# A change to a kernel

A Trainium2 kernel in raw Bass. Each change is traced through the code before it is run; then its result is given, and at the end why.

## The inputs

From the reference program:

~~~python
kernel_name = 'mk_gnn_preln_d1_gnn_r32_f0fe2a'
~~~

The reference program's inputs, by name, type and shape:

~~~text
x: float32 [50000, 160]
src: int32 [25000]
dst: int32 [25000]
edge_attr_32: float32 [25000, 32]
node_vec1: float32 [50000, 1]
L0_gnn_W1: float32 [64, 8, 64]
L0_gnn_W2: float32 [32, 8, 64]
L0_gnn_W3: float32 [64, 8, 32]
L0_gnn_W4: float32 [32, 8, 32]
L0_gnn_Wm: float32 [160, 160]
L0_gnn_bm: float32 [160]
L0_gnn_Wu: float32 [320, 160]
L0_gnn_bu: float32 [160]
~~~

## The kernel

This version passes the check below. Parts that the changes do not touch are left out, as marked.

~~~python
import numpy as np
import concourse.bass as bass
from concourse import mybir
from contextlib import ExitStack
N_NODES, N_EDGES = 50000, 25000
D, DE = 160, 32
MUL0, MUL1, MB = 64, 32, 8
P = 128
EPS = 1e-5
RPP = 8
GROUP = P * RPP
NG = -(-N_NODES // GROUP)
TAIL_ROWS = N_NODES - (NG - 1) * GROUP
TAIL_P = TAIL_ROWS // RPP
TAIL_A = TAIL_P // 16 * 16
XS = 4
TPC = 4
CHUNK = TPC * P
NC = -(-N_EDGES // CHUNK)
E_PAD = NC * CHUNK
OUT_ROWS = N_NODES + P
C_S1 = 1.0 / np.sqrt(2.0) / np.sqrt(MUL0 * MB)
C_S2 = 1.0 / np.sqrt(2.0) / (np.sqrt(3.0) * np.sqrt(MUL1 * MB))
C_V1 = 1.0 / np.sqrt(2.0) / np.sqrt(MUL0 * MB)
C_V2 = 1.0 / np.sqrt(2.0) / np.sqrt(MUL1 * MB)
def gnn_program(nc, x, dst_cols, src_cols, src_rows, attr_t, w1, w2, w3, w4, wm_bm_t, wu_top_a, wu_top_b,
                wu_bot, eye, delta, earlier, spare, out):
    f32, i32 = mybir.dt.float32, mybir.dt.int32
    ALU, ACT = mybir.AluOpType, mybir.ActivationFunctionType
    ctx = ExitStack()
    def sb(name, shape, dt=f32):
        return ctx.enter_context(nc.sbuf_tensor(name, shape, dt))
    def sem(name):
        return ctx.enter_context(nc.semaphore(name))
    with ctx:
        bank = [ctx.enter_context(nc.psum_tensor(f"bank{i}", [P, 512], f32)) for i in range(8)]
        ident = sb("ident", [P, P])
        deltas = sb("deltas", [P, MUL1])
        before = sb("before", [P, P])
        spare_row = sb("spare_row", [P, 1])
        w1_raw, w1_sb = sb("w1_raw", [P, 4, MUL0]), sb("w1_sb", [P, 4, MUL0])
        w2_raw, w2_sb = sb("w2_raw", [P, 2, MUL0]), sb("w2_sb", [P, 2, MUL0])
        w3_raw, w3_sb = sb("w3_raw", [MUL0, 2, P]), sb("w3_sb", [MUL0, 2, P])
# ... lines 44 to 59 left out
        node_ln = (r0, r1, r2, rstd, nbias)
        dst_sb = sb("dst_sb", [P, 2, TPC], i32)
        src_sb = sb("src_sb", [P, 2, TPC], i32)
        src_f = sb("src_f", [P, TPC])
        src_row = sb("src_row", [P, 2, CHUNK], i32)
        attr = sb("attr", [P, 2, 8, CHUNK])
        xg = sb("xg", [P, 2, TPC, D])
# ... lines 67 to 69 left out
        hg = sb("hg", [P, 2, TPC, 5, 4, 32])
        xsT = sb("xsT", [MUL0, CHUNK])
        xv2 = sb("xv2", [P, CHUNK])
        p_xs = sb("p_xs", [P, 2, 2, CHUNK])
        p_v2 = sb("p_v2", [P, 3, 2, CHUNK])
        p_d = sb("p_d", [P, 3, 2, CHUNK])
        p_y = sb("p_y", [P, 2, 3, CHUNK])
        equal = sb("equal", [P, 2, TPC, P])
        scrap = sb("scrap", [P, TPC, P])
        n_before = sb("n_before", [P, TPC])
        to_spare = sb("to_spare", [P, TPC])
        shift = sb("shift", [P, TPC])
        row_f = sb("row_f", [P, 2, TPC])
        row_i = sb("row_i", [P, 2, TPC], i32)
        tp_s = sb("tp_s", [P, CHUNK])
        tp_v = sb("tp_v", [3 * MUL1 + 1, CHUNK])
        raw_msg = sb("raw_msg", [P, TPC, D])
        msg = sb("msg", [P, 2, TPC, D])
        zero_rows = sb("zero_rows", [P, D])
        w_in, w_in2 = sem("w_in"), sem("w_in2")
        wut_ready = sem("wut_ready")
# ... lines 91 to 105 left out
        front_full, taken = sem("front_full"), sem("taken")
        s_full, v_full, raw_full, msg_full = (sem(n) for n in ("s_full", "v_full", "raw_full", "msg_full"))
        xsT_ready, xv2_ready, s_ready, v_ready, raw_ready, msg_ready = (
            sem(n) for n in ("xsT_ready", "xv2_ready", "s_ready", "v_ready", "raw_ready", "msg_ready"))
        pool_d1, pool_d = sem("pool_d1"), sem("pool_d")
        eq_ready, eq_step, row_ready = sem("eq_ready"), sem("eq_step"), sem("row_ready")
        spare_in = sem("spare_in")
        added = sem("added")
        msg_free = sem("msg_free")
        passed_dve, passed_pool = sem("passed_dve"), sem("passed_pool")
        block = ctx.enter_context(nc.Block())
        def bcast(ap, shape):
            return ap.broadcast_to(shape)
        def hg_block(s, t, n):
            return hg[:, s, t, n].rearrange("p b a -> p (b a)")
        def hg_scalars(s, t):
            return hg[:, s, t].rearrange("p n b a -> p (n b a)")[:, 96:96 + P]
        def rows_of(dram, g):
            return dram[bass.ds(g * GROUP, GROUP), :].rearrange("(p r) d -> p r d", r=RPP)
        TB = (NG - 1) * GROUP
        def tail_of(dram, p0, p1):
            return dram[TB + p0 * RPP:TB + p1 * RPP, :].rearrange("(p r) d -> p r d", r=RPP)
        def newton(eng, ns, var, mean, s, std, ln, std_sem, value, step, step0, done):
            r0, r1, r2, rstd, nbias = ln
            eng.wait_ge(std_sem, value)
            nc.vector.reciprocal(r0[:], std[:]).then_inc(step, 1)
            eng.wait_ge(step, step0 + 1)
            ns.scalar_tensor_tensor(r1[:], var, EPS, r0[:], ALU.add, ALU.mult).then_inc(step, 1)
            eng.wait_ge(step, step0 + 2)
            ns.scalar_tensor_tensor(r2[:], r1[:], -0.5, r0[:], ALU.mult, ALU.mult).then_inc(step, 1)
            eng.wait_ge(step, step0 + 3)
            ns.scalar_tensor_tensor(rstd[:, s], r2[:], 1.5, r0[:], ALU.add, ALU.mult).then_inc(step, 1)
            eng.wait_ge(step, step0 + 4)
            ns.scalar_tensor_tensor(nbias[:, s], mean, -1.0, rstd[:, s], ALU.mult, ALU.mult).then_inc(done, 1)
        N_W, N_W2 = 3, 11
        @block.sync
        def _(sp):
            node_loads = [(ident[:], eye), (wut_a[:], wu_top_a), (wut_b[:], wu_top_b)]
            edge_loads = [
                (deltas[:], delta), (before[:], earlier), (spare_row[:], spare),
                (w1_raw[:], w1), (w2_raw[:], w2), (w3_raw[:], w3), (w4_raw[:], w4),
                (wmT_a[:], wm_bm_t[0:P, :]), (wmT_b[:], wm_bm_t[P:D, :]),
                (wub_a[:], wu_bot[0:P, :]), (wub_b[:], wu_bot[P:D, :]),
            ]
            assert len(node_loads) == N_W and len(edge_loads) == N_W2
            sp.dma_start(x_sb[:, 0], rows_of(x, 0)).then_inc(x_in[0], 16)
            for dst, src in node_loads:
                sp.dma_start(dst, src).then_inc(w_in, 16)
            for g in range(1, XS):
                sp.dma_start(x_sb[:, g], rows_of(x, g)).then_inc(x_in[g], 16)
            for dst, src in edge_loads:
                sp.dma_start(dst, src).then_inc(w_in2, 16)
            def edge_load(c, j, gathered=None, reused=True, paced=True):
                s, z = j % 2, (j + 1) % 2
                if gathered is not None:
                    sp.wait_ge(xg_in[z], gathered)
                    sp.dma_start(dst_sb[:, z], dst_cols[c + 1]).then_inc(dst_in[z], 16)
                if reused:
                    sp.wait_ge(row_ready, c - 1)
                sp.dma_start(src_sb[:, s], src_cols[c]).then_inc(src_in[s], 16)
                sp.dma_start(src_row[:, s], src_rows[c].partition_broadcast(P)).then_inc(src_in[s], 16)
                if reused:
                    sp.wait_ge(taken, 6 * (c - 1))
                    sp.wait_ge(pool_d, c - 1)
                for b in range(4):
                    if paced and b:
                        sp.wait_ge(added, 64 * (c - 3) + 16 * b + 16)
                    sp.dma_start(attr[32 * b:32 * b + 32, s], attr_t[c, b].partition_broadcast(32)).then_inc(attr_in[s], 16)
            for c in range(2):
                sp.dma_start(dst_sb[:, c], dst_cols[c]).then_inc(dst_in[c], 16)
            edge_load(0, 0, reused=False, paced=False)
            def store(g, j):
                sp.wait_ge(y_ready, (g + 1) * 4)
                sp.dma_start(rows_of(out, g), y_sb[:, j % 2]).then_inc(y_out[j % 2], 16)
            def load(g, j):
                sp.dma_start(x_sb[:, j % XS], rows_of(x, g)).then_inc(x_in[j % XS], 16)
            with sp.Fori(0, (NG - 5) // XS) as q:
                for j in range(XS):
                    store(q * XS + j, j)
                    load(q * XS + j + XS, j)
            for g in range(NG - 5, NG - 1):
                store(g, g)
                if g + XS == NG - 1:
                    sp.dma_start(x_sb[0:TAIL_A, g % XS], tail_of(x, 0, TAIL_A)).then_inc(x_in[g % XS], 16)
                    sp.dma_start(x_sb[TAIL_A:TAIL_P, g % XS], tail_of(x, TAIL_A, TAIL_P)).then_inc(x_in[g % XS], 16)
            sp.wait_ge(y_ready, NG * 4)
            s = (NG - 1) % 2
            sp.dma_start(tail_of(out, 0, TAIL_A), y_sb[0:TAIL_A, s]).then_inc(y_out[s], 16)
            sp.dma_start(tail_of(out, TAIL_A, TAIL_P), y_sb[TAIL_A:TAIL_P, s]).then_inc(y_out[s], 16)
            edge_load(1, 1, 64, reused=False, paced=False)
            edge_load(2, 2, 64, paced=False)
# ... lines 197 to 200 left out
            edge_load(NC - 1, NC - 1)
            sp.wait_ge(added, 16 * (1 + TPC * NC))
        @block.tensor
        def _(pe):
            pe.wait_ge(wut_ready, 2)
            def transpose_half(n, s, half):
                pe.wait_ge(h_ready, n + 1)
                ta, tb = bank[half], bank[2 + half]
                for pair in range(2):
                    h2 = hn[:, s, 2 * half + pair]
                    nc.tensor.transpose(ta[:, 2 * pair * P:2 * pair * P + P], h2[:, 0:P], ident[:])
                    nc.tensor.transpose(ta[:, 2 * pair * P + P:2 * pair * P + 2 * P], h2[:, 2 * P:3 * P], ident[:])
                    last = nc.tensor.transpose(tb[:, pair * P:pair * P + P], h2[:, P:2 * P], ident[:])
                last.then_inc(hT_full, 1)
            def update_half(n, half, first=False):
                pe.wait_ge(hT_ready, n + 1)
                for t in range(2):
                    if not first:
                        pe.wait_ge(y_ready, 2 * n + t - 3)
                    o = bank[4 + 2 * half + t]
                    for pair in range(2):
                        tt, k0 = 2 * pair + t, 64 * t
                        nc.tensor.matmul(o[:, pair * D:pair * D + D], hT_a[:, half, tt * P:tt * P + P], wut_a[:, t],
                                         start=(pair == 0), stop=False, skip_group_check=True)
                        last = nc.tensor.matmul(
                            o[:, pair * D:pair * D + D], hT_b[k0:k0 + 64, half, pair * P:pair * P + P],
                            wut_b[k0:k0 + 64, :], start=False, stop=(pair == 1), skip_group_check=True)
                    last.then_inc(out_full, 1)
            def node_group(g, j):
                transpose_half(2 * g, j % 2, 0)
                update_half(2 * g - 1, 1)
                transpose_half(2 * g + 1, j % 2, 1)
                update_half(2 * g, 0)
# ... lines 234 to 244 left out
            update_half(2 * NG - 1, 1)
            def front_x(s, pos, n):
                for t in range(TPC):
                    lhs = hg_scalars(s, t) if n is None else hg_block(s, t, n)
                    last = nc.tensor.transpose(bank[pos % 4][:, t * P:t * P + P], lhs, ident[:])
                last.then_inc(front_full, 1)
            def front_y(pos, j):
                nc.tensor.matmul(bank[pos % 4][:], w3_sb[:, j, :], xsT[:], start=True, stop=True).then_inc(front_full, 1)
            def scalars(w, n, p, first=False, last=False):
                for j in range(2):
                    mm = nc.tensor.matmul(bank[4][MUL0 * j:MUL0 * j + MUL0, :], w[:, n(j), :], p[:, j, :],
                                          start=first, stop=last)
                if last:
                    mm.then_inc(s_full, 1)
            def vectors(w, p, first=False, last=False):
                for i in range(3):
                    mm = nc.tensor.matmul(bank[5][MUL1 * i:MUL1 * i + MUL1, :], w, p(i), start=first, stop=last)
                return mm
            def messages(half):
                for u in range(2):
                    t = 2 * half + u
                    nc.tensor.matmul(bank[6][:, u * D:u * D + D], tp_s[:, t * P:t * P + P], wc_s[:],
                                     start=(u == 0), stop=False, skip_group_check=True)
                    mm = nc.tensor.matmul(bank[6][:, u * D:u * D + D], tp_v[:, t * P:t * P + P], wc_v[:],
                                          start=False, stop=(u == 1), skip_group_check=True)
                mm.then_inc(raw_full, 1)
            def merge(half, z):
                for u in range(2):
                    t = 2 * half + u
                    mm = nc.tensor.matmul(bank[7][:, u * D:u * D + D], equal[:, z, t, :], raw_msg[:, t, :],
                                          start=(u == 0), stop=(u == 1), skip_group_check=True)
                mm.then_inc(msg_full, 1)
            def combine_weights():
                for rows, o, p0 in ((slice(0, MUL0), bank[6], 0), (slice(0, MUL0), bank[6], MUL0),
                                    (slice(MUL0, D + 1), bank[7], 0)):
                    p1 = p0 + rows.stop - rows.start
                    nc.tensor.matmul(o[p0:p1, 0:D], wmT_a[:, rows], wub_a[:], start=True, stop=False)
                    nc.tensor.matmul(o[p0:p1, 0:D], wmT_b[:, rows], wub_b[:], start=False, stop=True).then_inc(wc_mm, 1)
            def edge_chunk(k, j, front=True, back=True):
                s, z = j % 2, (j + 1) % 2
                if front:
                    pe.wait_ge(g_h, k + 1)
                    if back:
                        pe.wait_ge(taken, 6 * k - 2)
                    front_x(s, 0, None)
                    if back:
                        pe.wait_ge(xv2_ready, k)
                        pe.wait_ge(taken, 6 * k - 1)
                    front_x(s, 1, 0)
                    front_x(s, 2, 1)
                if back:
                    pe.wait_ge(pool_d1, k)
                    scalars(w2_sb, lambda j: j, p_d[:, 2], last=True)
                if front:
                    if back:
                        pe.wait_ge(taken, 6 * k)
                    front_x(s, 3, 2)
                if not back:
                    pe.wait_ge(y_ready, 4 * NG)
                    pe.wait_ge(w_in2, 16 * N_W2)
                    combine_weights()
                    pe.wait_ge(w_ready, 4)
                if back:
                    pe.wait_ge(taken, 6 * k)
                    pe.wait_ge(pool_d, k)
                    pe.wait_ge(v_ready, k)
                    vectors(deltas[:], lambda i: p_y[:, 0, i], first=True)
                    vectors(deltas[:], lambda i: p_y[:, 1, i])
                    vectors(w4_sb[:, 0, :], lambda i: p_v2[:, i, 0])
                    vectors(w4_sb[:, 1, :], lambda i: p_v2[:, i, 1], last=True).then_inc(v_full, 1)
                if front:
                    pe.wait_ge(taken, 6 * k + 1)
                    pe.wait_ge(s_ready, k + 1)
                    scalars(w1_sb, lambda j: j, p_xs[:, 0], first=True)
                    pe.wait_ge(xsT_ready, k + 1)
                    front_x(s, 4, 3)
                    pe.wait_ge(taken, 6 * k + 2)
                    scalars(w1_sb, lambda j: 2 + j, p_xs[:, 1])
                    front_x(s, 5, 4)
                if back:
                    if not front or isinstance(k, int):
                        pe.wait_ge(w_ready, 7)
                    pe.wait_ge(s_ready, k + 1)
                    pe.wait_ge(v_ready, k + 1)
                    pe.wait_ge(raw_ready, 2 * k)
                    messages(0)
                if front:
                    front_y(6, 0)
                    pe.wait_ge(taken, 6 * k + 3)
                    scalars(w2_sb, lambda j: j, p_d[:, 0])
                if back:
                    pe.wait_ge(eq_ready, k)
                    pe.wait_ge(raw_ready, 2 * k + 1)
                    pe.wait_ge(msg_ready, 2 * k)
                    merge(0, z)
                    messages(1)
                if front:
                    front_y(7, 1)
                    pe.wait_ge(taken, 6 * k + 4)
                    scalars(w2_sb, lambda j: j, p_d[:, 1])
                if back:
                    pe.wait_ge(raw_ready, 2 * k + 2)
                    pe.wait_ge(msg_ready, 2 * k + 1)
                    merge(1, z)
            edge_chunk(0, 0, back=False)
# ... lines 350 to 356 left out
        def _(act):
            def node_sqrt(g):
                act.wait_ge(mv_ready, g + 1)
                nc.scalar.activation(std[:], mv[:, :, 1], ACT.Sqrt, bias=eps_ap[:]).then_inc(std_ready, 1)
            def node_norm(g, j, half):
                s = j % 2
                act.wait_ge(norm_ready, g + 1)
                for t in range(4 * half, 4 * half + 4):
                    at = 224 * (t % 2)
                    last = nc.scalar.activation(hn[:, s, t // 2, at:at + D], x_sb[:, j % XS, t], ACT.Relu,
                                                bias=nbias[:, s, t:t + 1], scale=rstd[:, s, t:t + 1])
                last.then_inc(h_ready, 1)
            def node_evac(n, half):
                act.wait_ge(hT_full, n + 1)
                nc.scalar.activation(hT_a[:, half], bank[half][:], ACT.Copy)
                nc.scalar.activation(hT_b[:, half], bank[2 + half][:, 0:256], ACT.Copy).then_inc(hT_ready, 1)
            def node_group(g, j, norm_next=True, sqrt_next=True):
                node_norm(g, j, 1)
                node_evac(2 * g, 0)
                if norm_next:
                    node_norm(g + 1, j + 1, 0)
                node_evac(2 * g + 1, 1)
                if sqrt_next:
                    node_sqrt(g + 2)
            act.wait_ge(prep, 1)
            node_sqrt(0)
            node_norm(0, 0, 0)
            node_sqrt(1)
            node_group(0, 0)
            act.wait_ge(w_in2, 16 * N_W2)
            nc.scalar.activation(w1_sb[:], w1_raw[:], ACT.Copy, scale=float(C_S1)).then_inc(w_ready, 1)
            nc.scalar.activation(w2_sb[:], w2_raw[:], ACT.Copy, scale=float(C_S2)).then_inc(w_ready, 1)
            nc.scalar.activation(w3_sb[:], w3_raw[:], ACT.Copy, scale=float(C_V1)).then_inc(w_ready, 1)
            nc.scalar.activation(w4_sb[:], w4_raw[:], ACT.Copy, scale=float(C_V2)).then_inc(w_ready, 1)
            with act.Fori(0, (NG - 5) // 4) as q:
                for j in range(1, 5):
# ... lines 393 to 395 left out
            def edge_sqrt(c):
                act.wait_ge(g_mv, c + 1)
                nc.scalar.activation(e_std[:], e_mv[:, :, 1], ACT.Sqrt, bias=eps_ap[:]).then_inc(g_std, 1)
            def edge_norm(c, j, tiles, free=True):
                s = j % 2
                if tiles[0] == 0:
                    act.wait_ge(g_norm, c + 1)
                    if free:
                        act.wait_ge(front_full, 8 * c - 10)
                for t in tiles:
                    norm = dict(bias=e_nbias[:, s, t:t + 1], scale=e_rstd[:, s, t:t + 1])
                    sc = xg[:, s, t, 0:MUL0].rearrange("p (n a) -> p n a", n=2)
                    vc = xg[:, s, t, MUL0:D].rearrange("p (a i) -> p i a", i=3)
                    nc.scalar.activation(hg[:, s, t, 0:2], sc.unsqueeze(2).broadcast_to([P, 2, 4, 32]), ACT.Relu, **norm)
                    last = nc.scalar.activation(hg[:, s, t, 2:5], vc.unsqueeze(2).broadcast_to([P, 3, 4, 32]), ACT.Relu, **norm)
                if t == TPC - 1:
                    last.then_inc(g_h, 1)
            def raw_out(k, half):
                act.wait_ge(raw_full, 2 * k - 1 + half)
                nc.scalar.activation(raw_msg[:, 2 * half:2 * half + 2],
                                     bank[6][:, 0:2 * D].rearrange("p (t d) -> p t d", t=2),
                                     ACT.Copy).then_inc(raw_ready, 1)
            def msg_out(k, z, half):
                act.wait_ge(msg_full, 2 * k - 1 + half)
                if half == 0:
                    act.wait_ge(msg_free, k)
                    act.wait_ge(row_ready, k)
                    nc.scalar.activation(row_i[:, z], row_f[:, z], ACT.Copy)
                nc.scalar.activation(
                    msg[:, z, 2 * half:2 * half + 2], bank[7][:, 0:2 * D].rearrange("p (t d) -> p t d", t=2),
                    ACT.Copy).then_inc(msg_ready, 1)
            def edge_chunk(k, j, front=True, back=True, ahead=True):
                s, z = j % 2, (j + 1) % 2
                if front:
                    act.wait_ge(front_full, 8 * k + 1)
                    nc.scalar.activation(xsT[:], bank[0][0:MUL0, :], ACT.Copy).then_inc(xsT_ready, 1)
                if not back:
                    act.wait_ge(wc_mm, 3)
                    nc.scalar.activation(wc_s[0:MUL0], bank[6][0:MUL0, 0:D], ACT.Copy).then_inc(w_ready, 1)
                    nc.scalar.activation(wc_s[MUL0:P], bank[6][MUL0:P, 0:D], ACT.Copy).then_inc(w_ready, 1)
                    nc.scalar.activation(wc_v[:], bank[7][0:3 * MUL1 + 1, 0:D], ACT.Copy).then_inc(w_ready, 1)
                if back:
                    act.wait_ge(s_full, k)
                    nc.scalar.activation(tp_s[:], bank[4][:], ACT.Copy).then_inc(s_ready, 1)
                if ahead:
                    edge_sqrt(k + 1)
                if back:
                    act.wait_ge(v_full, k)
                    nc.scalar.activation(tp_v[0:3 * MUL1], bank[5][0:3 * MUL1, :], ACT.Copy).then_inc(v_ready, 1)
                if ahead:
                    edge_norm(k + 1, j + 1, [0], free=back)
                if front:
                    act.wait_ge(front_full, 8 * k + 6)
                    if back:
                        act.wait_ge(pool_d, k)
                    nc.scalar.activation(xv2[:], bank[1][:], ACT.Copy).then_inc(xv2_ready, 1)
                if ahead:
                    edge_norm(k + 1, j + 1, [1], free=back)
                if back:
                    raw_out(k, 0)
                if ahead:
                    edge_norm(k + 1, j + 1, [2, 3], free=back)
                if back:
                    msg_out(k, z, 0)
                    raw_out(k, 1)
                    msg_out(k, z, 1)
# ... lines 462 to 476 left out
        def _(dve):
# ... lines 478 to 481 left out
            nc.vector.memset(pads[:, :, :, 1:32], 0.0)
            nc.vector.memset(pads[:, :, :, 0:1], 1.0).then_inc(prep, 1)
            def add_identity():
                dve.wait_ge(w_in, 16 * N_W)
                for o, one in ((wut_a[:, 0, 0:P], ident[:]), (wut_a[:, 1, D - P:D], ident[:]),
                               (wut_b[0:D - P, P:D], ident[0:D - P, 0:D - P]),
                               (wut_b[96:P, 0:32], ident[96:P, 96:P])):
                    last = nc.vector.tensor_tensor(o, o, one, ALU.add)
                last.then_inc(wut_ready, 2)
            def node_stats(g, j, arrived):
                s = j % 2
                dve.wait_ge(x_in[j % XS], arrived)
                for t in range(RPP):
                    last = nc.vector.bn_stats(bst[:, t], x_sb[:, j % XS, t])
                last.then_inc(stats_done, 1)
                dve.wait_ge(stats_done, g + 1)
                dve.sem_inc(passed_dve, 1)
                for t in range(RPP):
                    last = nc.vector.bn_aggr(mv[:, t], bst[:, t])
                last.then_inc(mv_ready, 1)
            def node_newton(g, j):
                newton(dve, nc.vector, mv[:, :, 1], mv[:, :, 0], j % 2, std, node_ln, std_ready, g + 1,
                       rstd_step, 4 * g, norm_ready)
            def node_add(g, j, half, y_free=None):
                s = j % 2
                if y_free is not None and half == 0:
                    dve.wait_ge(y_out[s], y_free)
                for b in range(2 * half, 2 * half + 2):
                    dve.wait_ge(out_full, 4 * g + b + 1)
                    r0_, r1_ = 4 * (b // 2) + b % 2, 4 * (b // 2) + 4
                    nc.vector.tensor_tensor(
                        y_sb[:, s, r0_:r1_:2], bank[4 + b][:, 0:2 * D].rearrange("p (t d) -> p t d", t=2),
                        x_sb[:, j % XS, r0_:r1_:2], ALU.add).then_inc(y_ready, 1)
            def node_group(g, j, arrived=None, y_free=None):
                if arrived is not None:
                    node_stats(g + 2, j + 2, arrived)
                node_add(g, j, 0, y_free)
                if arrived is not None:
                    node_newton(g + 2, j + 2)
                node_add(g, j, 1)
            def edge_stats(c, j, arrived):
                dve.wait_ge(xg_in[j % 2], arrived)
                for t in range(TPC):
                    last = nc.vector.bn_stats(e_bst[:, t], xg[:, j % 2, t])
                last.then_inc(g_stats, 1)
                dve.wait_ge(g_stats, c + 1)
                dve.sem_inc(passed_dve, 1)
                for t in range(TPC):
                    last = nc.vector.bn_aggr(e_mv[:, t], e_bst[:, t])
                last.then_inc(g_mv, 1)
            def edge_newton(c, j):
                newton(dve, nc.vector, e_mv[:, :, 1], e_mv[:, :, 0], j % 2, e_std, edge_ln, g_std, c + 1,
                       g_step, 4 * c, g_norm)
# ... lines 535 to 550 left out
                    edge_newton(0, 0)
            def times(o, pos, a):
                n = a.shape[1]
                return nc.vector.tensor_tensor(o, bank[pos % 4][:].unsqueeze(1).broadcast_to([P, n, CHUNK]), a, ALU.mult)
            def rows(k, s, arrived):
                dve.wait_ge(src_in[s], 2 * arrived)
                nc.vector.tensor_copy(src_f[:], src_sb[:, s]).then_inc(eq_step, 1)
                dve.wait_ge(eq_step, 4 * k + 1)
                for t in range(TPC):
                    nc.vector.scalar_tensor_tensor(
                        scrap[:, t], src_row[:, s, t * P:t * P + P], src_f[:, t:t + 1], before[:],
                        ALU.is_equal, ALU.mult, accum_out=n_before[:, t:t + 1])
                    last = nc.vector.tensor_scalar(equal[:, s, t], src_row[:, s, t * P:t * P + P], src_f[:, t:t + 1],
                                                   None, ALU.is_equal)
                last.then_inc(eq_ready, 1)
                nc.vector.tensor_scalar(to_spare[:], src_f[:], -1.0, spare_row[:], ALU.mult, ALU.add).then_inc(eq_step, 1)
                dve.wait_ge(eq_ready, k + 1)
                dve.wait_ge(eq_step, 4 * k + 2)
                nc.vector.scalar_tensor_tensor(shift[:], n_before[:], 0.5, to_spare[:], ALU.is_gt, ALU.mult).then_inc(eq_step, 2)
                dve.wait_ge(eq_step, 4 * k + 4)
                nc.vector.tensor_tensor(row_f[:, s], shift[:], src_f[:], ALU.add).then_inc(row_ready, 1)
            def edge_chunk(k, j, arrived, arrived2, prev=True, ahead=True):
                s = j % 2
                dve.wait_ge(attr_in[s], 4 * arrived)
                for h in range(2):
                    dve.wait_ge(front_full, 8 * k + 2 + h)
                    times(p_xs[:, h], 1 + h, attr[:, s, 0:2]).then_inc(taken, 1)
                if ahead:
                    edge_stats(k + 1, j + 1, arrived2)
                for i in range(2):
                    dve.wait_ge(front_full, 8 * k + 4 + i)
                    times(p_d[:, i], 3 + i, attr[:, s, 2 + 2 * i:4 + 2 * i])
                    if ahead and i == 0:
                        edge_newton(k + 1, j + 1)
                    if prev and i == 0:
                        dve.wait_ge(v_full, k)
                    times(p_v2[:, i], 3 + i, attr[:, s, 0:2]).then_inc(taken, 1)
                rows(k, s, arrived)
                for u in range(2):
                    dve.wait_ge(front_full, 8 * k + 7 + u)
                    times(p_y[:, u], 6 + u, attr[:, s, 2 + u:8:2]).then_inc(taken, 1)
            edge_chunk(0, 0, 16, 64, prev=False)
            with dve.Fori(0, (NC - 3) // 2) as m:
                edge_chunk(2 * m + 1, 1, 16 * m + 16, 64 * m + 128)
                edge_chunk(2 * m + 2, 2, 16 * m + 32, 64 * m + 128)
            n = NC // 2
            edge_chunk(NC - 2, NC - 2, 16 * n, 64 * n + 64)
            edge_chunk(NC - 1, NC - 1, 16 * n + 16, 0, ahead=False)
        @block.gpsimd
        def _(pool):
            pool.wait_ge(prep, 1)
            pool.sem_inc(msg_free, 2)
            pool.dma_start(out[N_NODES:OUT_ROWS, :], zero_rows[:]).then_inc(added, 16)
            def gather(s, t):
                nc.gpsimd.indirect_dma_start(
                    out=xg[:, s, t], out_offset=None, in_=x,
                    in_offset=bass.IndirectOffsetOnAxis(ap=dst_sb[:, s, t:t + 1], axis=0)).then_inc(xg_in[s], 16)
            def scatter(k2, s, t):
                if t == 0:
                    pool.wait_ge(msg_ready, 2 * k2 + 3)
                if t == 2:
                    pool.wait_ge(msg_ready, 2 * k2 + 4)
                pool.wait_ge(added, 64 * k2 + 16 * t + 16)
                pool.sem_inc(passed_pool, 1)
                nc.gpsimd.indirect_dma_start(
                    out=out, out_offset=bass.IndirectOffsetOnAxis(ap=row_i[:, s, t:t + 1], axis=0),
                    in_=msg[:, s, t], in_offset=None, compute_op=ALU.add).then_inc(added, 16)
            def product(o, s, n, done):
                nc.gpsimd.tensor_tensor(o, xv2[:].unsqueeze(1).broadcast_to([P, 2, CHUNK]),
                                        attr[:, s, n:n + 2], ALU.mult).then_inc(done, 1)
            def edge_chunk(k, j, arrived, arrived_attr, gathers=True, products=True, scatters=True):
                s = j % 2
                first = isinstance(k, int) and k == 0
                if scatters:
                    scatter(k - 2, s, 0)
                if gathers:
                    pool.wait_ge(dst_in[s], arrived)
                    pool.wait_ge(g_h, k + 1)
                    pool.sem_inc(passed_pool, 1)
                    gather(s, 0)
                    gather(s, 1)
                if scatters:
                    scatter(k - 2, s, 1)
                if gathers:
                    gather(s, 2)
                    gather(s, 3)
                if scatters:
                    scatter(k - 2, s, 2)
                if products:
                    pool.wait_ge(attr_in[s], arrived_attr)
                    pool.wait_ge(xv2_ready, k + 1)
                    product(p_d[:, 2], s, 6, pool_d1)
                if scatters:
                    scatter(k - 2, s, 3)
                if products:
                    if not first:
                        pool.wait_ge(v_full, k)
                    product(p_v2[:, 2], s, 0, pool_d)
                if scatters:
                    pool.wait_ge(added, 64 * k - 48)
                    pool.sem_inc(msg_free, 1)
            for s in range(2):
                pool.wait_ge(dst_in[s], 16)
                pool.sem_inc(passed_pool, 1)
                for t in range(TPC):
# ... lines 656 to 668 left out
def kernel(**inputs):
# ... lines 670 to 677 left out
    attr = _np.concatenate([get("edge_attr_32"), _np.zeros((pad, DE), _np.float32)])
# ... lines 679 to 684 left out
    eye = _np.eye(D, dtype=_np.float32)
    bu, none = get("L0_gnn_bu").reshape(1, D), _np.zeros((31, D), _np.float32)
    arrays = {
# ... lines 688 to 698 left out
        "wu_top_b": _np.concatenate([wu[P:D], bu, none, bu, none, wu[:32]]),
        "wu_bot": wu[D:], "eye": eye[:P, :P],
        "delta": _np.tile(eye[:MUL1, :MUL1], (4, 1)),
        "earlier": _np.tril(_np.ones((P, P), _np.float32), -1),
        "spare": (N_NODES + _np.arange(P, dtype=_np.float32)).reshape(P, 1),
    }
    nc = _bacc.Bacc("TRN2", target_bir_lowering=False, num_devices=1)
    args = {}
    for name, a in arrays.items():
        arrays[name] = a = _np.ascontiguousarray(a)
        args[name] = nc.dram_tensor(name, a.shape, _mybir.dt.from_np(a.dtype), kind="ExternalInput").ap()
    out = nc.dram_tensor("out", (OUT_ROWS, D), _mybir.dt.float32, kind="ExternalOutput").ap()
# ... lines 711 to 714 left out
~~~

## The check

Each version is built for the chip and then run in the instruction-level simulator with its race detector on. The run must end, and the outputs must be finite and agree with the reference within bounds. A version can fail by a data race, a semaphore race, a deadlock, NaN or inf, wrong values, a read of memory that it has not written, or a refusal by the build. The simulator fills memory that was never written with NaN and refuses most reads of bytes that still belong to an earlier tile.

## Change 1, to the kernel above

~~~diff
--- before.py
+++ after.py
@@ -24,7 +24,7 @@
 C_V1 = 1.0 / np.sqrt(2.0) / np.sqrt(MUL0 * MB)
 C_V2 = 1.0 / np.sqrt(2.0) / np.sqrt(MUL1 * MB)
 def gnn_program(nc, x, dst_cols, src_cols, src_rows, attr_t, w1, w2, w3, w4, wm_bm_t, wu_top_a, wu_top_b,
-                wu_bot, eye, delta, earlier, spare, out):
+                wu_bot, eye, delta, places, spare, out):
     f32, i32 = mybir.dt.float32, mybir.dt.int32
     ALU, ACT = mybir.AluOpType, mybir.ActivationFunctionType
     ctx = ExitStack()
@@ -36,7 +36,7 @@
         bank = [ctx.enter_context(nc.psum_tensor(f"bank{i}", [P, 512], f32)) for i in range(8)]
         ident = sb("ident", [P, P])
         deltas = sb("deltas", [P, MUL1])
-        before = sb("before", [P, P])
+        place = sb("place", [P, TPC + 1])
         spare_row = sb("spare_row", [P, 1])
         w1_raw, w1_sb = sb("w1_raw", [P, 4, MUL0]), sb("w1_sb", [P, 4, MUL0])
         w2_raw, w2_sb = sb("w2_raw", [P, 2, MUL0]), sb("w2_sb", [P, 2, MUL0])
@@ -60,7 +60,7 @@
         node_ln = (r0, r1, r2, rstd, nbias)
         dst_sb = sb("dst_sb", [P, 2, TPC], i32)
         src_sb = sb("src_sb", [P, 2, TPC], i32)
-        src_f = sb("src_f", [P, TPC])
+        src_f = sb("src_f", [P, 2, TPC])
         src_row = sb("src_row", [P, 2, CHUNK], i32)
         attr = sb("attr", [P, 2, 8, CHUNK])
         xg = sb("xg", [P, 2, TPC, D])
@@ -75,16 +75,13 @@
         p_d = sb("p_d", [P, 3, 2, CHUNK])
         p_y = sb("p_y", [P, 2, 3, CHUNK])
         equal = sb("equal", [P, 2, TPC, P])
-        scrap = sb("scrap", [P, TPC, P])
-        n_before = sb("n_before", [P, TPC])
-        to_spare = sb("to_spare", [P, TPC])
+        to_spare = sb("to_spare", [P, 2, TPC])
         shift = sb("shift", [P, TPC])
-        row_f = sb("row_f", [P, 2, TPC])
         row_i = sb("row_i", [P, 2, TPC], i32)
         tp_s = sb("tp_s", [P, CHUNK])
         tp_v = sb("tp_v", [3 * MUL1 + 1, CHUNK])
-        raw_msg = sb("raw_msg", [P, TPC, D])
-        msg = sb("msg", [P, 2, TPC, D])
+        raw_msg = sb("raw_msg", [P, TPC, D + 1])
+        msg = sb("msg", [P, 2, TPC, D + 1])
         zero_rows = sb("zero_rows", [P, D])
         w_in, w_in2 = sem("w_in"), sem("w_in2")
         wut_ready = sem("wut_ready")
@@ -108,7 +105,8 @@
         xsT_ready, xv2_ready, s_ready, v_ready, raw_ready, msg_ready = (
             sem(n) for n in ("xsT_ready", "xv2_ready", "s_ready", "v_ready", "raw_ready", "msg_ready"))
         pool_d1, pool_d = sem("pool_d1"), sem("pool_d")
-        eq_ready, eq_step, row_ready = sem("eq_ready"), sem("eq_step"), sem("row_ready")
+        eq_ready, eq_step, place_ready = sem("eq_ready"), sem("eq_step"), sem("place_ready")
+        row_step, row_ready = sem("row_step"), sem("row_ready")
         spare_in = sem("spare_in")
         added = sem("added")
         msg_free = sem("msg_free")
@@ -118,8 +116,6 @@
             return ap.broadcast_to(shape)
         def hg_block(s, t, n):
             return hg[:, s, t, n].rearrange("p b a -> p (b a)")
-        def hg_scalars(s, t):
-            return hg[:, s, t].rearrange("p n b a -> p (n b a)")[:, 96:96 + P]
         def rows_of(dram, g):
             return dram[bass.ds(g * GROUP, GROUP), :].rearrange("(p r) d -> p r d", r=RPP)
         TB = (NG - 1) * GROUP
@@ -142,7 +138,7 @@
         def _(sp):
             node_loads = [(ident[:], eye), (wut_a[:], wu_top_a), (wut_b[:], wu_top_b)]
             edge_loads = [
-                (deltas[:], delta), (before[:], earlier), (spare_row[:], spare),
+                (deltas[:], delta), (place[:], places), (spare_row[:], spare),
                 (w1_raw[:], w1), (w2_raw[:], w2), (w3_raw[:], w3), (w4_raw[:], w4),
                 (wmT_a[:], wm_bm_t[0:P, :]), (wmT_b[:], wm_bm_t[P:D, :]),
                 (wub_a[:], wu_bot[0:P, :]), (wub_b[:], wu_bot[P:D, :]),
@@ -161,7 +157,7 @@
                     sp.wait_ge(xg_in[z], gathered)
                     sp.dma_start(dst_sb[:, z], dst_cols[c + 1]).then_inc(dst_in[z], 16)
                 if reused:
-                    sp.wait_ge(row_ready, c - 1)
+                    sp.wait_ge(eq_ready, c - 1)
                 sp.dma_start(src_sb[:, s], src_cols[c]).then_inc(src_in[s], 16)
                 sp.dma_start(src_row[:, s], src_rows[c].partition_broadcast(P)).then_inc(src_in[s], 16)
                 if reused:
@@ -245,11 +241,10 @@
             update_half(2 * NG - 1, 1)
             def front_x(s, pos, n):
                 for t in range(TPC):
-                    lhs = hg_scalars(s, t) if n is None else hg_block(s, t, n)
-                    last = nc.tensor.transpose(bank[pos % 4][:, t * P:t * P + P], lhs, ident[:])
+                    last = nc.tensor.transpose(bank[pos][:, t * P:t * P + P], hg_block(s, t, n), ident[:])
                 last.then_inc(front_full, 1)
             def front_y(pos, j):
-                nc.tensor.matmul(bank[pos % 4][:], w3_sb[:, j, :], xsT[:], start=True, stop=True).then_inc(front_full, 1)
+                nc.tensor.matmul(bank[pos][:], w3_sb[:, j, :], xsT[:], start=True, stop=True).then_inc(front_full, 1)
             def scalars(w, n, p, first=False, last=False):
                 for j in range(2):
                     mm = nc.tensor.matmul(bank[4][MUL0 * j:MUL0 * j + MUL0, :], w[:, n(j), :], p[:, j, :],
@@ -271,7 +266,7 @@
             def merge(half, z):
                 for u in range(2):
                     t = 2 * half + u
-                    mm = nc.tensor.matmul(bank[7][:, u * D:u * D + D], equal[:, z, t, :], raw_msg[:, t, :],
+                    mm = nc.tensor.matmul(bank[7][:, u * (D + 1):(u + 1) * (D + 1)], equal[:, z, t, :], raw_msg[:, t, :],
                                           start=(u == 0), stop=(u == 1), skip_group_check=True)
                 mm.then_inc(msg_full, 1)
             def combine_weights():
@@ -285,20 +280,19 @@
                 if front:
                     pe.wait_ge(g_h, k + 1)
                     if back:
-                        pe.wait_ge(taken, 6 * k - 2)
-                    front_x(s, 0, None)
+                        pe.wait_ge(xv2_ready, k)
+                    front_x(s, 0, 0)
                     if back:
-                        pe.wait_ge(xv2_ready, k)
                         pe.wait_ge(taken, 6 * k - 1)
-                    front_x(s, 1, 0)
-                    front_x(s, 2, 1)
+                    front_x(s, 1, 1)
+                    front_x(s, 3, 3)
                 if back:
                     pe.wait_ge(pool_d1, k)
                     scalars(w2_sb, lambda j: j, p_d[:, 2], last=True)
                 if front:
                     if back:
                         pe.wait_ge(taken, 6 * k)
-                    front_x(s, 3, 2)
+                    front_x(s, 2, 2)
                 if not back:
                     pe.wait_ge(y_ready, 4 * NG)
                     pe.wait_ge(w_in2, 16 * N_W2)
@@ -316,22 +310,23 @@
                     pe.wait_ge(taken, 6 * k + 1)
                     pe.wait_ge(s_ready, k + 1)
                     scalars(w1_sb, lambda j: j, p_xs[:, 0], first=True)
-                    pe.wait_ge(xsT_ready, k + 1)
-                    front_x(s, 4, 3)
+                    pe.wait_ge(xsT_ready, 2 * k + 1)
+                    front_x(s, 0, 4)
                     pe.wait_ge(taken, 6 * k + 2)
                     scalars(w1_sb, lambda j: 2 + j, p_xs[:, 1])
-                    front_x(s, 5, 4)
                 if back:
                     if not front or isinstance(k, int):
+                        pe.wait_ge(place_ready, 1)
                         pe.wait_ge(w_ready, 7)
                     pe.wait_ge(s_ready, k + 1)
                     pe.wait_ge(v_ready, k + 1)
                     pe.wait_ge(raw_ready, 2 * k)
                     messages(0)
                 if front:
-                    front_y(6, 0)
+                    pe.wait_ge(xsT_ready, 2 * k + 2)
+                    front_y(1, 0)
                     pe.wait_ge(taken, 6 * k + 3)
-                    scalars(w2_sb, lambda j: j, p_d[:, 0])
+                    scalars(w2_sb, lambda j: j, p_d[:, 1])
                 if back:
                     pe.wait_ge(eq_ready, k)
                     pe.wait_ge(raw_ready, 2 * k + 1)
@@ -339,9 +334,9 @@
                     merge(0, z)
                     messages(1)
                 if front:
-                    front_y(7, 1)
                     pe.wait_ge(taken, 6 * k + 4)
-                    scalars(w2_sb, lambda j: j, p_d[:, 1])
+                    front_y(2, 1)
+                    scalars(w2_sb, lambda j: j, p_d[:, 0])
                 if back:
                     pe.wait_ge(raw_ready, 2 * k + 2)
                     pe.wait_ge(msg_ready, 2 * k + 1)
@@ -401,7 +396,7 @@
                 if tiles[0] == 0:
                     act.wait_ge(g_norm, c + 1)
                     if free:
-                        act.wait_ge(front_full, 8 * c - 10)
+                        act.wait_ge(front_full, 7 * c - 9)
                 for t in tiles:
                     norm = dict(bias=e_nbias[:, s, t:t + 1], scale=e_rstd[:, s, t:t + 1])
                     sc = xg[:, s, t, 0:MUL0].rearrange("p (n a) -> p n a", n=2)
@@ -412,23 +407,24 @@
                     last.then_inc(g_h, 1)
             def raw_out(k, half):
                 act.wait_ge(raw_full, 2 * k - 1 + half)
-                nc.scalar.activation(raw_msg[:, 2 * half:2 * half + 2],
+                nc.scalar.activation(raw_msg[:, 2 * half:2 * half + 2, 0:D],
                                      bank[6][:, 0:2 * D].rearrange("p (t d) -> p t d", t=2),
                                      ACT.Copy).then_inc(raw_ready, 1)
             def msg_out(k, z, half):
                 act.wait_ge(msg_full, 2 * k - 1 + half)
                 if half == 0:
                     act.wait_ge(msg_free, k)
-                    act.wait_ge(row_ready, k)
-                    nc.scalar.activation(row_i[:, z], row_f[:, z], ACT.Copy)
                 nc.scalar.activation(
-                    msg[:, z, 2 * half:2 * half + 2], bank[7][:, 0:2 * D].rearrange("p (t d) -> p t d", t=2),
+                    msg[:, z, 2 * half:2 * half + 2],
+                    bank[7][:, 0:2 * (D + 1)].rearrange("p (t d) -> p t d", t=2),
                     ACT.Copy).then_inc(msg_ready, 1)
             def edge_chunk(k, j, front=True, back=True, ahead=True):
                 s, z = j % 2, (j + 1) % 2
                 if front:
-                    act.wait_ge(front_full, 8 * k + 1)
-                    nc.scalar.activation(xsT[:], bank[0][0:MUL0, :], ACT.Copy).then_inc(xsT_ready, 1)
+                    for h in range(2):
+                        act.wait_ge(front_full, 7 * k + 1 + h)
+                        nc.scalar.activation(xsT[32 * h:32 * h + 32], bank[h][32 * h:32 * h + 32, :],
+                                             ACT.Copy).then_inc(xsT_ready, 1)
                 if not back:
                     act.wait_ge(wc_mm, 3)
                     nc.scalar.activation(wc_s[0:MUL0], bank[6][0:MUL0, 0:D], ACT.Copy).then_inc(w_ready, 1)
@@ -445,10 +441,10 @@
                 if ahead:
                     edge_norm(k + 1, j + 1, [0], free=back)
                 if front:
-                    act.wait_ge(front_full, 8 * k + 6)
+                    act.wait_ge(front_full, 7 * k + 5)
                     if back:
                         act.wait_ge(pool_d, k)
-                    nc.scalar.activation(xv2[:], bank[1][:], ACT.Copy).then_inc(xv2_ready, 1)
+                    nc.scalar.activation(xv2[:], bank[0][:], ACT.Copy).then_inc(xv2_ready, 1)
                 if ahead:
                     edge_norm(k + 1, j + 1, [1], free=back)
                 if back:
@@ -551,51 +547,58 @@
                     edge_newton(0, 0)
             def times(o, pos, a):
                 n = a.shape[1]
-                return nc.vector.tensor_tensor(o, bank[pos % 4][:].unsqueeze(1).broadcast_to([P, n, CHUNK]), a, ALU.mult)
-            def rows(k, s, arrived):
+                return nc.vector.tensor_tensor(o, bank[pos][:].unsqueeze(1).broadcast_to([P, n, CHUNK]), a, ALU.mult)
+            def equality(k, s, arrived):
                 dve.wait_ge(src_in[s], 2 * arrived)
-                nc.vector.tensor_copy(src_f[:], src_sb[:, s]).then_inc(eq_step, 1)
-                dve.wait_ge(eq_step, 4 * k + 1)
+                nc.vector.tensor_copy(src_f[:, s], src_sb[:, s]).then_inc(eq_step, 1)
+                dve.wait_ge(eq_step, k + 1)
+                nc.vector.tensor_scalar(to_spare[:, s], src_f[:, s], -1.0, spare_row[:], ALU.mult, ALU.add)
                 for t in range(TPC):
-                    nc.vector.scalar_tensor_tensor(
-                        scrap[:, t], src_row[:, s, t * P:t * P + P], src_f[:, t:t + 1], before[:],
-                        ALU.is_equal, ALU.mult, accum_out=n_before[:, t:t + 1])
-                    last = nc.vector.tensor_scalar(equal[:, s, t], src_row[:, s, t * P:t * P + P], src_f[:, t:t + 1],
+                    last = nc.vector.tensor_scalar(equal[:, s, t], src_row[:, s, t * P:t * P + P], src_f[:, s, t:t + 1],
                                                    None, ALU.is_equal)
                 last.then_inc(eq_ready, 1)
-                nc.vector.tensor_scalar(to_spare[:], src_f[:], -1.0, spare_row[:], ALU.mult, ALU.add).then_inc(eq_step, 1)
-                dve.wait_ge(eq_ready, k + 1)
-                dve.wait_ge(eq_step, 4 * k + 2)
-                nc.vector.scalar_tensor_tensor(shift[:], n_before[:], 0.5, to_spare[:], ALU.is_gt, ALU.mult).then_inc(eq_step, 2)
-                dve.wait_ge(eq_step, 4 * k + 4)
-                nc.vector.tensor_tensor(row_f[:, s], shift[:], src_f[:], ALU.add).then_inc(row_ready, 1)
+            def rows(c, j):
+                s = j % 2
+                dve.wait_ge(msg_ready, 2 * c + 4)
+                nc.vector.scalar_tensor_tensor(shift[:], msg[:, s, :, D], place[:, TPC:TPC + 1], to_spare[:, s],
+                                               ALU.is_gt, ALU.mult).then_inc(row_step, 1)
+                dve.wait_ge(row_step, c + 1)
+                nc.vector.tensor_tensor(row_i[:, s], shift[:], src_f[:, s], ALU.add).then_inc(row_ready, 1)
             def edge_chunk(k, j, arrived, arrived2, prev=True, ahead=True):
                 s = j % 2
                 dve.wait_ge(attr_in[s], 4 * arrived)
                 for h in range(2):
-                    dve.wait_ge(front_full, 8 * k + 2 + h)
-                    times(p_xs[:, h], 1 + h, attr[:, s, 0:2]).then_inc(taken, 1)
+                    dve.wait_ge(front_full, 7 * k + 1 + h)
+                    times(p_xs[:, h], h, attr[:, s, 0:2]).then_inc(taken, 1)
+                    if h == 0 and not (isinstance(k, int) and k < 2):
+                        rows(k - 2, j)
                 if ahead:
                     edge_stats(k + 1, j + 1, arrived2)
-                for i in range(2):
-                    dve.wait_ge(front_full, 8 * k + 4 + i)
-                    times(p_d[:, i], 3 + i, attr[:, s, 2 + 2 * i:4 + 2 * i])
-                    if ahead and i == 0:
+                for n, i in enumerate((1, 0)):
+                    dve.wait_ge(front_full, 7 * k + 3 + n)
+                    times(p_d[:, i], 2 + i, attr[:, s, 2 + 2 * i:4 + 2 * i])
+                    if ahead and n == 0:
                         edge_newton(k + 1, j + 1)
-                    if prev and i == 0:
+                    if prev and n == 0:
                         dve.wait_ge(v_full, k)
-                    times(p_v2[:, i], 3 + i, attr[:, s, 0:2]).then_inc(taken, 1)
-                rows(k, s, arrived)
+                    times(p_v2[:, i], 2 + i, attr[:, s, 0:2]).then_inc(taken, 1)
+                equality(k, s, arrived)
                 for u in range(2):
-                    dve.wait_ge(front_full, 8 * k + 7 + u)
-                    times(p_y[:, u], 6 + u, attr[:, s, 2 + u:8:2]).then_inc(taken, 1)
+                    dve.wait_ge(front_full, 7 * k + 6 + u)
+                    times(p_y[:, u], 1 + u, attr[:, s, 2 + u:8:2]).then_inc(taken, 1)
+            dve.wait_ge(w_in2, 16 * N_W2)
+            nc.vector.tensor_copy(raw_msg[:, :, D], place[:, 0:TPC]).then_inc(place_ready, 1)
             edge_chunk(0, 0, 16, 64, prev=False)
-            with dve.Fori(0, (NC - 3) // 2) as m:
-                edge_chunk(2 * m + 1, 1, 16 * m + 16, 64 * m + 128)
+            edge_chunk(1, 1, 16, 128)
+            with dve.Fori(0, (NC - 5) // 2) as m:
                 edge_chunk(2 * m + 2, 2, 16 * m + 32, 64 * m + 128)
+                edge_chunk(2 * m + 3, 3, 16 * m + 32, 64 * m + 192)
             n = NC // 2
+            edge_chunk(NC - 3, NC - 3, 16 * n, 64 * n)
             edge_chunk(NC - 2, NC - 2, 16 * n, 64 * n + 64)
             edge_chunk(NC - 1, NC - 1, 16 * n + 16, 0, ahead=False)
+            rows(NC - 2, NC - 2)
+            rows(NC - 1, NC - 1)
         @block.gpsimd
         def _(pool):
             pool.wait_ge(prep, 1)
@@ -607,14 +610,12 @@
                     in_offset=bass.IndirectOffsetOnAxis(ap=dst_sb[:, s, t:t + 1], axis=0)).then_inc(xg_in[s], 16)
             def scatter(k2, s, t):
                 if t == 0:
-                    pool.wait_ge(msg_ready, 2 * k2 + 3)
-                if t == 2:
-                    pool.wait_ge(msg_ready, 2 * k2 + 4)
+                    pool.wait_ge(row_ready, k2 + 1)
                 pool.wait_ge(added, 64 * k2 + 16 * t + 16)
                 pool.sem_inc(passed_pool, 1)
                 nc.gpsimd.indirect_dma_start(
                     out=out, out_offset=bass.IndirectOffsetOnAxis(ap=row_i[:, s, t:t + 1], axis=0),
-                    in_=msg[:, s, t], in_offset=None, compute_op=ALU.add).then_inc(added, 16)
+                    in_=msg[:, s, t, 0:D], in_offset=None, compute_op=ALU.add).then_inc(added, 16)
             def product(o, s, n, done):
                 nc.gpsimd.tensor_tensor(o, xv2[:].unsqueeze(1).broadcast_to([P, 2, CHUNK]),
                                         attr[:, s, n:n + 2], ALU.mult).then_inc(done, 1)
@@ -699,7 +700,7 @@
         "wu_top_b": _np.concatenate([wu[P:D], bu, none, bu, none, wu[:32]]),
         "wu_bot": wu[D:], "eye": eye[:P, :P],
         "delta": _np.tile(eye[:MUL1, :MUL1], (4, 1)),
-        "earlier": _np.tril(_np.ones((P, P), _np.float32), -1),
+        "places": (2.0 ** (60 - _np.arange(P, dtype=_np.float64)).reshape(P, 1) * [[1] * TPC + [2.5]]).astype(_np.float32),
         "spare": (N_NODES + _np.arange(P, dtype=_np.float32)).reshape(P, 1),
     }
     nc = _bacc.Bacc("TRN2", target_bir_lowering=False, num_devices=1)
~~~

### Trace

1. The hunks, in order.
 - The argument, tile and input `before`/`earlier` become `place [P, 5]`/`places`.
 - `src_f` and `to_spare` get two slots. `scrap`, `n_before` and `row_f` go. `raw_msg` and `msg` rows grow to 161.
 - Semaphores `place_ready` and `row_step` are added, and `hg_scalars` goes.
 - SP reuse of `src_sb`/`src_row` now waits on `eq_ready`.
 - PE: positions become plain banks 0 to 3. Seven `front_full` increments per chunk replace eight, and `merge` is 161 wide.
 - ACT: `xsT` is copied in two halves from banks 0 and 1, `xv2` comes from bank 0, and the `row_i` copy goes.
 - DVE: `rows` splits into `equality` and a delayed `rows(k - 2, j)`; the Fori is re-peeled.
 - Pool: the scatter waits on `row_ready` and sends columns `0:D`.

2. `front_full` in PE order: bank 0 (n=0) gives 7k+1, bank 1 (n=1) 7k+2, bank 3 (n=3) 7k+3, bank 2 (n=2) 7k+4, bank 0 (n=4) 7k+5, `front_y(1, 0)` 7k+6, `front_y(2, 1)` 7k+7. The DVE waits 7k+1+h with bank h, then 7k+3 with i=1 on bank 3, 7k+4 with i=0 on bank 2, and 7k+6+u with bank 1+u. ACT takes 7k+1+h for `xsT` and 7k+5 for `xv2`. All match, including vector component i in bank 2+i.

3. Contents of `xsT`. `hg_block(s, t, 0)` is 32 channels repeated four times, so after the transpose `bank[0][0:32]` holds channels 0-31. `bank[1][32:64]` is the second copy of channels 32-63. The two copies fill partitions 0-63 correctly, and `front_y` waits `xsT_ready` 2k+2.

4. PE overwrites. `taken` per chunk: h0 6k+1, h1 6k+2, i=1 6k+3, i=0 6k+4, y0 6k+5, y1 6k+6.
 - Bank 0 at the start of chunk k needs the old `xv2` read: `xv2_ready, k`.
 - Bank 1 needs the previous y0: 6(k-1)+5 = 6k-1, waited.
 - Bank 3 needs the previous i=1, 6k-3, covered by 6k-1.
 - Bank 2 needs y1, 6k, waited.
 - Bank 0 again needs `taken` 6k+1 and `xsT_ready` 2k+1, both waited.
 - `front_y(1, 0)` needs 6k+2 and `xsT_ready` 2k+2; `front_y(2, 1)` needs 6k+4. All are waited.

 Every PE write is ordered after its bank's readers.

5. Do two readers meet on a bank? At 7k+1 ACT runs `activation(xsT[32 * h:32 * h + 32], bank[h]...` while the DVE runs `times(p_xs[:, h], h, ...)`. Both touch bank 0, quadrant 0, and nothing orders them; bank 1, quadrant 1 repeats it at 7k+2. Before the change only ACT read position 0 in bank 0. The Trainium skill's PSUM page says ScalarE and VectorE reading one bank and quadrant together raise `PSUM_COLLISION` on the chip. Both are reads, so the bytes cannot change in an ordering sense. Whether the simulator's detector counts two reads as a conflict is not shown by the code. The point stays open as the main risk.

6. Operand reuse behind PE.
 - `p_xs`, `p_d[:, 0:2]` and `equal` are rewritten after `front_full` of chunk k, which follows all PE work of chunk k-1 in program order. The TensorE page states that matmuls complete in order.
 - `p_v2` waits `v_full, k` at n=0, so i=1 is covered and i=0 follows.
 - `p_y` is written after 7k+6, past `vectors`.
 - `hg` of chunk c-2 is last read by the transpose numbered 7(c-2)+5 = 7c-9, exactly the ACT wait.

7. DVE loop. NC = 49. Chunks 0 and 1 are peeled, the Fori has 22 trips (k = 2 to 45), then 46, 47, 48. For `arrived`: chunk 2 needs 32 (m=0: 32), chunk 3 needs 32, chunk 46 is the 24th of slot 0 and n = 24, chunk 48 needs 400 = 16n+16. For `arrived2`: chunk 1 waits 128 for chunk 2; chunk 3 waits 192 for chunk 4; chunk 46 waits 64·24; chunk 47 waits 1600. Correct. `rows` runs for c = 0 to 46 inside the chunks and 47, 48 after them, so `row_step` c+1 is met only by its own increment.

8. `msg_ready` in `rows`. The old scatter waited 2·k2+3 and 2·k2+4, and the unchanged `merge(0, z)` waits 2k for chunk k-1, which implies a start count of 2. Chunk c is therefore complete at 2c+4. For c = k-2 that is 2k, reached in ACT's chunk k-1. That work needs `equality` of chunk k-2 and `msg_free` k-1 from Pool's chunk k-2, all earlier than the DVE's wait in chunk k.

9. Could Pool and SP close a cycle? Pool chunk k waits `row_ready` k-1, set by the DVE after h0 of chunk k. That needs `attr` of chunk k, whose pacing reaches `added` 64(k-2): scatters 0 to 2 of chunk k-3, issued in Pool chunk k-1 before its products. `front_x(s, 0, 0)` needs `g_h` k+1 and `xv2_ready` k, both from ACT chunk k-1. Gathers for chunk k+1 belong to Pool chunk k-1. Dependencies point backwards, so no cycle appears. The Pool tail is left out, but the last `rows` calls supply `row_ready` 49.

10. Same-engine reads on the DVE. `to_spare` carries no increment. Later `equal` writes on the same queue end in `eq_ready`; PE's `merge` waits on it, ACT follows, and `rows` waits ACT's `msg_ready`. The semaphore chain reaches the read. `src_f` goes through `eq_step` k+1, and `shift` through `row_step`. `equality(k)` comes after `rows(k-2)` in program order, with the `g_stats` wait of `edge_stats` between them up to k = 47; chunk 48 has no such wait.

11. `row_i`, `msg` and SP reuse. `rows(c)` rewrites `row_i` of chunk c-2; its `msg_ready` passed ACT's `msg_free` c+1, granted after Pool saw those scatters land. ACT rewrites `msg` after `msg_free`, which follows `row_ready`, so the DVE's column read is covered. `src_row` and `src_sb` are last read before `eq_ready` c-1.

12. Column D. The DVE waits `w_in2`, then writes `raw_msg[:, :, D]`. PE waits `place_ready` before `messages(0)`, so both `merge` and ACT's later neighbouring writes follow. `merge` spans 322 fp32 of 512 in bank 7, inside one bank.

13. Values. The group sum is over 2^(60-e). A first member sees less than 2·2^(60-m); a member with an earlier equal sees at least 3·2^(60-m). The threshold 2.5·2^(60-m) separates them, and fp32 rounding cannot cross it. The range 2^60 to 2^-67 is normal fp32, and the products are by 0 or 1. `row_i` takes integers of at most 50127, exact in fp32 and converted on the write. Operands of `scalar_tensor_tensor` are [P, 4], a [P, 1] scalar and [P, 4], all SBUF. Memory shrinks on balance: `scrap` alone was 2 KiB per partition.

14. Weighing: counts and arithmetic close. The riskiest new access is the paired ACT and DVE read of banks 0 and 1. As a data race it lacks a write, and the PE rewrite is held by `pe.wait_ge(xsT_ready, 2 * k + 1)` and `taken` 6k+1. If the detector counts read against read, B would be the failure. The forecast is a pass, with that doubt.

Verdict before the run: it passes the check (chance of passing: 66 in 100).

### Result

The version failed with a data race.

~~~text
PsumBankConflict: PSUM bank conflict (core 0): Activation READ(bank0) and the earlier DVE READ(bank0) both use PSUM bank 0, partitions 0-31, and nothing orders them: the earlier instruction is DVE instruction #1249 and engine Activation is only synchronized with DVE instructions through #1243.
Prior Instruction I-1932 : DVE TensorTensor wait:S[front_full]>=1 out=[dt.float32@p_xs_set:[[2048, 128], [1, 1024]]] in=[dt.float32@bank0_set:[[512, 128], [0, 2], [1, 512]], dt.float32@attr_set:[[8192, 128], [1, 1024]]] op=AluOpType.mult  update:S[taken]++1
Current Instruction I-1266 : ACT Activation wait:S[front_full]>=1 out=[dt.float32@xsT_set:[[512, 32], [1, 512]]] in=[dt.float32@bank0_set:[[512, 32], [1, 512]], 0, 1, 0] func=ActivationFunctionType.Copy  update:S[xsT_ready]++1
~~~

## Why change 1 failed

Another version passed the same check. Against the failing version:

~~~diff
--- before.py
+++ after.py
@@ -76,7 +76,7 @@
         p_y = sb("p_y", [P, 2, 3, CHUNK])
         equal = sb("equal", [P, 2, TPC, P])
         to_spare = sb("to_spare", [P, 2, TPC])
-        shift = sb("shift", [P, TPC])
+        shift = sb("shift", [P, 2, TPC])
         row_i = sb("row_i", [P, 2, TPC], i32)
         tp_s = sb("tp_s", [P, CHUNK])
         tp_v = sb("tp_v", [3 * MUL1 + 1, CHUNK])
@@ -550,6 +550,8 @@
                 return nc.vector.tensor_tensor(o, bank[pos][:].unsqueeze(1).broadcast_to([P, n, CHUNK]), a, ALU.mult)
             def equality(k, s, arrived):
                 dve.wait_ge(src_in[s], 2 * arrived)
+                if not (isinstance(k, int) and k < 2):
+                    dve.wait_ge(row_ready, k - 1)
                 nc.vector.tensor_copy(src_f[:, s], src_sb[:, s]).then_inc(eq_step, 1)
                 dve.wait_ge(eq_step, k + 1)
                 nc.vector.tensor_scalar(to_spare[:, s], src_f[:, s], -1.0, spare_row[:], ALU.mult, ALU.add)
@@ -560,15 +562,15 @@
             def rows(c, j):
                 s = j % 2
                 dve.wait_ge(msg_ready, 2 * c + 4)
-                nc.vector.scalar_tensor_tensor(shift[:], msg[:, s, :, D], place[:, TPC:TPC + 1], to_spare[:, s],
+                nc.vector.scalar_tensor_tensor(shift[:, s], msg[:, s, :, D], place[:, TPC:TPC + 1], to_spare[:, s],
                                                ALU.is_gt, ALU.mult).then_inc(row_step, 1)
                 dve.wait_ge(row_step, c + 1)
-                nc.vector.tensor_tensor(row_i[:, s], shift[:], src_f[:, s], ALU.add).then_inc(row_ready, 1)
+                nc.vector.tensor_tensor(row_i[:, s], shift[:, s], src_f[:, s], ALU.add).then_inc(row_ready, 1)
             def edge_chunk(k, j, arrived, arrived2, prev=True, ahead=True):
                 s = j % 2
                 dve.wait_ge(attr_in[s], 4 * arrived)
                 for h in range(2):
-                    dve.wait_ge(front_full, 7 * k + 1 + h)
+                    dve.wait_ge(xsT_ready, 2 * k + 1 + h)
                     times(p_xs[:, h], h, attr[:, s, 0:2]).then_inc(taken, 1)
                     if h == 0 and not (isinstance(k, int) and k < 2):
                         rows(k - 2, j)
~~~

The rule comes from the PSUM skill page and the message: two engines must not read the same PSUM bank and quadrant at the same time.

After PE's `front_x(s, 0, 0)` raises `front_full` to 7k+1, two waiters are released together. ACT runs `nc.scalar.activation(xsT[32 * h:32 * h + 32], bank[h][32 * h:32 * h + 32, :]`. The DVE runs `times(p_xs[:, h], h, attr[:, s, 0:2])`, which reads all 128 partitions of `bank[h]`. Neither waits for the other. At k=0, h=0 both printed instructions, I-1932 and I-1266, wait for `front_full` at 1 and share bank 0, partitions 0-31, as the message says. By the code, h=1 repeats it on bank 1, partitions 32-63; the message does not name that pair.

The repair replaces the DVE wait by `dve.wait_ge(xsT_ready, 2 * k + 1 + h)`. ACT raises `xsT_ready` on completing the copy from `bank[h]`, and itself waited for `front_full`, so the DVE still sees PE's data. Both pairs are ordered: a cure. The other lines that differ, the second `shift` slot and the `row_ready` wait, touch no PSUM bank.

A chip would be harmed when the reads overlap. The PSUM page measured ScalarE-read with VectorE-read raising `PSUM_COLLISION`, with readers mostly getting wrong data. This kernel on a chip: not run.

The trace in hindsight. Step 5 found the exact pair, both banks and the page's rule, then left it open because "Whether the simulator's detector counts two reads as a conflict is not shown by the code." Step 14 then forecast a pass, saying that "As a data race it lacks a write". That assumed that only a write makes a conflict. The page cited in step 5 counts reads against reads, so the printed material already gave reason to forecast a failure.

The kernel before the change also showed it. There only ACT read position 0 in bank 0, and the DVE's position 4 in that bank came after PE's `pe.wait_ge(xsT_ready, k + 1)`. The change gave the DVE position 0 as well, and with it that separation went.

Step 4 is correct but covers only PE's overwrites. Step 14's remark that the PE rewrite is held does not bear on two readers.

To carry over. When a change lets ScalarE and VectorE both read a matmul or transpose result after the same semaphore value, check each shared PSUM bank and 32-partition quadrant for an order between the two reads. Two reads count as a conflict.
